# A change to a kernel

A Trainium2 kernel in raw Bass. Each change is traced through the code before it is run; then its result is given, and at the end why.

## The inputs

The reference program's inputs, by name, type and shape:

~~~text
dense_ctx: float32 [2048, 16]
ids: int32 [2048, 32]
tbl_0: float32 [125000, 16]
tbl_1: float32 [12500, 16]
tbl_2: float32 [1000, 16]
tbl_3: float32 [1250, 16]
tbl_4: float32 [12500, 16]
tbl_5: float32 [1000, 16]
tbl_6: float32 [1250, 16]
tbl_7: float32 [12500, 16]
tbl_8: float32 [1250, 16]
tbl_9: float32 [12500, 16]
tbl_10: float32 [1250, 16]
tbl_11: float32 [1250, 16]
tbl_12: float32 [1250, 16]
tbl_13: float32 [125000, 16]
tbl_14: float32 [1250, 16]
tbl_15: float32 [12500, 16]
tbl_16: float32 [12500, 16]
tbl_17: float32 [125000, 16]
tbl_18: float32 [12500, 16]
tbl_19: float32 [1250, 16]
tbl_20: float32 [1000, 16]
tbl_21: float32 [12500, 16]
tbl_22: float32 [1000, 16]
tbl_23: float32 [125000, 16]
tbl_24: float32 [12500, 16]
tbl_25: float32 [125000, 16]
tbl_26: float32 [12500, 16]
tbl_27: float32 [1250, 16]
tbl_28: float32 [12500, 16]
tbl_29: float32 [1000, 16]
tbl_30: float32 [125000, 16]
tbl_31: float32 [125000, 16]
W_top1: float32 [208, 512]
b_top1: float32 [512]
W_top2: float32 [512, 256]
b_top2: float32 [256]
W_top3: float32 [256, 1]
L0_rec_W0: float32 [32, 32, 64]
L0_rec_W1: float32 [32, 64, 64]
L0_rec_W2: float32 [32, 64, 64]
~~~

## The kernel

This version passes the check below. Lines that stand in the diff are not repeated here, as marked.

~~~python
import concourse.bass as bass
from concourse import mybir
from contextlib import ExitStack
F32 = mybir.dt.float32
I32 = mybir.dt.int32
ALU = mybir.AluOpType
ACT = mybir.ActivationFunctionType
AX = mybir.AxisListType
P = 128
B, M, D, H = 2048, 32, 16, 64
NLAYER = 3
TILES = B // P
STEPS = 2 * TILES
CH = 512
DC = CH // P
COLS = 2 * CH
QUAD = 32
FB = 8
WIN = 8
ROWS = P + FB
ROWS_DMAS = 5
DRAM_STEPS = 4
A_TILES = 4
B_TILES = WIN - A_TILES
GROUPS = ((0, 2), (2, 2))
NA, NB_ = 3, 2
POOL_TILES = {1: (0, 2), 2: (4, 4)}
POOL_SLOT = {1: 4, 2: 0}
SLOT_TILES = 2
NSLOT = 4
SLOTS = {0: (("c", 0, 2), ("c", 2, 2)),
# ... lines 32 to 41 stand in the diff
for _s in range(STEPS + 1):
    ORDER += [(1, _s)] if _s < STEPS else []
    ORDER += [(0, _s + 1)] if 1 <= _s < STEPS - 1 else []
    ORDER += [(2, _s - 1)] if _s >= 1 else []
RUN = {run: n for n, run in enumerate(ORDER)}
FIRST_SLOT = {run: sum(len(SLOTS[layer]) for layer, _ in ORDER[:n]) for n, run in enumerate(ORDER)}
def x_slots_end(layer, s):
    return FIRST_SLOT[layer, s] + X_SLOTS
# ... lines 50 to 60 stand in the diff
def cin(nc, dense_t, ids, tables, w_top1, b_top1, w_top2, b_top2, w_top3, w0_pair, w0_swap,
        w0_own, w1, w2, rows_dram, z_dram, out):
    ctx = ExitStack()
    with ctx:
        def sb(name, shape, dt=F32):
            return ctx.enter_context(nc.sbuf_tensor(name, shape, dt))
        def ps(name, shape):
            return ctx.enter_context(nc.psum_tensor(name, shape, F32))
        def sem(name):
            return ctx.enter_context(nc.semaphore(name))
        ident = sb("ident", [P, P])
        ids_sb = sb("ids_sb", [P, IDS, M], I32)
        emb = [sb(f"emb{q}", [P, M, D]) for q in range(2)]
        x0t = sb("x0t", [H, 2, M // FB, P])
        partner = sb("partner", [P, 2, CH])
        squares = sb("squares", [M, 2, CH])
        rep_a = [sb(f"rep_a{n}", [P, A_TILES, COLS]) for n in range(NA)]
        rep_b = [sb(f"rep_b{n}", [P, B_TILES, COLS]) for n in range(NB_)]
        slots = [sb(f"slot{n}", [P, 2, SLOT_TILES, CH]) for n in range(NSLOT)]
        pool_prod = {layer: sb(f"pool_prod{layer}", [P, 2, n, CH]) for layer, (_, n) in POOL_TILES.items()}
        x_sb = {layer: sb(f"x_sb{layer}", [P, 2, CH]) for layer in (1, 2)}
        s_sb = {layer: sb(f"s_sb{layer}", [P, 2, CH]) for layer in (1, 2)}
        relu01 = sb("relu01", [P, P, D])
        relu2 = sb("relu2", [P, P, D])
        z01 = sb("z01", [P, P])
        z2 = sb("z2", [P, P])
        w0_sb = sb("w0_sb", [P, A_TILES, H])
        w0_own_sb = sb("w0_own_sb", [M, H])
        w12_sb = [sb(f"w{n}_sb", [P, 2 * WIN, H]) for n in (1, 2)]
        b1_sb = sb("b1_sb", [P, F1 // P])
        b2_sb = sb("b2_sb", [P, F2 // P])
        wt3 = sb("wt3", [P, F2 // P])
        w0_swap_sb = relu2[:, :, :].rearrange("p b d -> p (b d)")[:, 0:A_TILES * H]\
            .rearrange("p (t k) -> p t k", k=H)
        flat = [rep_a[n][:, :, :].rearrange("p a b -> p (a b)") for n in range(NA)]
        z_all = flat[2][:, 0:2 * B].rearrange("p (l n) -> p l n", l=2)
        flat_b = rep_b[0][:, :, :].rearrange("p a b -> p (a b)")
        wt1 = [flat_b[:, F1 * n:F1 * (n + 1)] for n in range(2)]
        wt2 = flat_b[:, 2 * F1:2 * F1 + 4 * F2].rearrange("p (t n) -> p t n", t=F1 // P)
        h1 = [flat[n // 2][:, 2 * B // 2 * (n % 2):2 * B // 2 * (n % 2 + 1)].rearrange("p (t c) -> p t c", t=F1 // P)
              for n in range(NB)]
        h2 = [pool_prod[2][:, :, :, :].rearrange("p c t n -> p (c t) n")[:, 2 * n:2 * n + 2, :] for n in range(NB)]
        y_sb = x_sb[1][:, 0, :]
        acc = [ps(f"acc{n}", [P, CH]) for n in range(2)]
# ... lines 105 to 117 stand in the diff
        rows_stored = [sem(f"rows_stored{n}") for n in range(2)]
        partner_in = sem("partner_in")
        partner_shown = sem("partner_shown")
        squared = sem("squared")
        rep_a_in = [[sem(f"rep_a{n}_in{g}") for g in range(len(GROUPS))] for n in range(NA)]
        rep_b_in = [[sem(f"rep_b{n}_in{g}") for g in range(len(GROUPS))] for n in range(NB_)]
        slot_full = sem("slot_full")
        slot_used = sem("slot_used")
        pool_full = {layer: sem(f"pool_full{layer}") for layer in (1, 2)}
        pool_used = {layer: sem(f"pool_used{layer}") for layer in (1, 2)}
        x_kept = {layer: sem(f"x_kept{layer}") for layer in (1, 2)}
        s_kept = {layer: sem(f"s_kept{layer}") for layer in (1, 2)}
        x_ready = {layer: sem(f"x_ready{layer}") for layer in (1, 2)}
        s_ready = {layer: sem(f"s_ready{layer}") for layer in (1, 2)}
        relu01_kept = [sem(f"relu{layer}_kept") for layer in range(2)]
        relu2_kept = sem("relu2_kept")
        z01_summed = sem("z01_summed")
        z2_summed = sem("z2_summed")
        z01_stored = sem("z01_stored")
        z2_stored = sem("z2_stored")
        mlp_in = sem("mlp_in")
        wt2_in = sem("wt2_in")
        z_early_in = sem("z_early_in")
        z_late_in = sem("z_late_in")
        mlp_full = sem("mlp_full")
        mlp_out = sem("mlp_out")
        y_stored = sem("y_stored")
        block = ctx.enter_context(nc.Block())
        def rep_tiles(s, t, n):
            if t < A_TILES:
                return rep_a[s % NA][:, t:t + n, :].rearrange("p t (c n) -> p c t n", c=2)
            return rep_b[s % NB_][:, t - A_TILES:t - A_TILES + n, :].rearrange("p t (c n) -> p c t n", c=2)
        def partner_rows(s, lo, hi, shift):
            return bass.AP(tensor=rows_dram.tensor,
                           offset=(ROWS * (s % DRAM_STEPS) + QUAD * lo + FB - shift) * COLS,
                           ap=[[QUAD * COLS, hi - lo], [COLS, FB], [1, COLS]])
        @block.sync
        def _(sp):
            def load_ids(i):
                if i >= IDS:
                    sp.wait_ge(gathered[i % 2], 16 * M * ((i - IDS) // 2 + 1))
                sp.dma_start(ids_sb[:, i % IDS, :], ids[bass.ts(i, P), :]).then_inc(ids_in[i % IDS], 16)
# ... lines 160 to 166 stand in the diff
                sp.wait_ge(x0t_ready, s // 2 + 1)
                of = x0t[:, s % 2, :, :]
                for n in range(QUAD // FB):
                    sp.dma_start(bass.AP(tensor=rows_dram.tensor,
                                         offset=(ROWS * (s % DRAM_STEPS) + FB * n) * COLS,
                                         ap=[[P, H], [QUAD * COLS, M // FB], [1, P]]), of).then_inc(rows_stored[s % 2], 16)
                sp.dma_start(bass.AP(tensor=rows_dram.tensor, offset=(ROWS * (s % DRAM_STEPS) + P) * COLS,
                                     ap=[[P, H], [1, P]]), of[:, 0, :]).then_inc(rows_stored[s % 2], 16)
            def windows(s, t, n):
                return bass.AP(tensor=rows_dram.tensor, offset=(ROWS * (s % DRAM_STEPS) + t) * COLS,
# ... lines 177 to 182 stand in the diff
                    sp.dma_start(rep_b[s % NB_][:, t:t + n, :], windows(s, A_TILES + t, n))\
# ... lines 184 to 196 stand in the diff
            def store_z2(j):
                sp.wait_ge(z2_summed, j + 1)
                for half in range(2):
                    sp.dma_start(z_dram[1, 0:H, bass.ts(2 * j + half, P)], z2[H * half:H * half + H, :])\
                        .then_inc(z2_stored, 16)
            for i in range(IDS):
                load_ids(i)
            sp.dma_start(w0_sb[:, :, :], w0_pair).then_inc(w0_in, 16)
            sp.dma_start(w0_swap_sb, w0_swap).then_inc(w0_in, 16)
            sp.dma_start(w0_own_sb[:, :], w0_own).then_inc(w0_in, 16)
            for n, w in enumerate((w1, w2)):
                sp.dma_start(w12_sb[n][:, :, :], w).then_inc(weights_in, 16)
            sp.dma_start(b1_sb[:, :], b_top1.rearrange("(t p) -> p t", p=P),
                         allow_slow_non_contiguous=True).then_inc(weights_in, 16)
            sp.dma_start(b2_sb[:, :], b_top2.rearrange("(t p) -> p t", p=P),
# ... lines 212 to 250 stand in the diff
            sp.wait_ge(z01_stored, 16 * early // P)
            sp.wait_ge(z2_stored, 16 * early // P)
            sp.dma_start(z_all[:, 0, 0:early], z_dram[0, :, 0:early]).then_inc(z_early_in, 16)
            sp.dma_start(z_all[0:H, 1, 0:early], z_dram[1, 0:H, 0:early]).then_inc(z_early_in, 16)
            sp.wait_ge(slot_full, x_slots_end(2, STEPS - 2))
            sp.wait_ge(pool_full[2], STEPS - 1)
            sp.dma_start(wt1[0], w_top1[0:2 * H, :]).then_inc(mlp_in, 16)
            sp.dma_start(wt1[1][0:H + D, :], w_top1[2 * H:, :]).then_inc(mlp_in, 16)
            sp.dma_start(wt2, w_top2.rearrange("(t p) n -> p t n", p=P)).then_inc(wt2_in, 16)
            store_z01(TILES - 1)
            sp.wait_ge(z01_stored, 16 * TILES)
            sp.dma_start(z_all[:, 0, early:], z_dram[0, :, early:]).then_inc(z_late_in, 16)
            store_z2(TILES // 2 - 1)
            sp.wait_ge(z2_stored, 16 * TILES)
            sp.dma_start(z_all[0:H, 1, early:], z_dram[1, 0:H, early:]).then_inc(z_late_in, 16)
            sp.wait_ge(mlp_out, NB * (F1 // P + F2 // P) + 1)
            sp.dma_start(out.rearrange("(n c) o -> n (c o)", c=CH), y_sb[0:P:P // NB, :]).then_inc(y_stored, 16)
            sp.wait_ge(y_stored, 16)
        @block.gpsimd
        def _(pool):
            def gather(i, ms):
# ... lines 272 to 277 stand in the diff
                        bass.IndirectOffsetOnAxis(ap=ids_sb[:, i % IDS, m:m + 1], axis=0),
                    ).then_inc(gathered[i % 2], 16)
            def gather_half(n):
                if n < 2 * TILES:
                    gather(n // 2, range(M // 2 * (n % 2), M // 2 * (n % 2 + 1)))
            def products(layer, s):
                t, n = POOL_TILES[layer]
                if layer == 1:
                    pool.wait_ge(rep_a_in[s % NA][0], 16 * (s // NA + 1))
                else:
                    for g in range(len(GROUPS)):
                        pool.wait_ge(rep_b_in[s % NB_][g], 16 * (s // NB_ + 1))
                pool.wait_ge(s_kept[layer], s + 1)
                if s > 0:
                    pool.wait_ge(pool_used[layer], s)
                nc.gpsimd.tensor_tensor(
                    pool_prod[layer][:, :, :, :],
                    s_sb[layer][:, :, :].unsqueeze(2).broadcast_to([P, 2, n, CH]),
                    rep_tiles(s, t, n), ALU.mult).then_inc(pool_full[layer], 1)
            nc.gpsimd.memset(ident[:, :], 0.0).then_inc(ident_made, 1)
            pool.wait_ge(ident_made, 1)
# ... lines 299 to 312 stand in the diff
                n = FIRST_SLOT[layer, s] + k
                of, t, width = SLOTS[layer][k]
                if n >= NSLOT:
# ... lines 316 to 321 stand in the diff
                    if layer == 1 and t >= A_TILES:
                        dve.wait_ge(rep_b_in[s % NB_][(t - A_TILES) // 2], 16 * (s // NB_ + 1))
                    dve.wait_ge(x_ready[layer], s + 1)
                    x = x_ps
                else:
                    dve.wait_ge(s_ready[layer], s + 1)
                    x = s_ps
                nc.vector.tensor_tensor(slots[n % NSLOT][:, :, 0:width, :],
                                        x[:, :, :].unsqueeze(2).broadcast_to([P, 2, width, CH]),
                                        rep_tiles(s, t, width), ALU.mult).then_inc(slot_full, 1)
            def sum01(i):
                dve.wait_ge(relu01_kept[0], 2 * i + 2)
                dve.wait_ge(relu01_kept[1], 2 * i + 2)
                if i > 0:
                    dve.wait_ge(z01_stored, 16 * i)
                nc.vector.tensor_reduce(z01[:, :], relu01[:, :, :], AX.X, ALU.add).then_inc(z01_summed, 1)
            def sum2(j):
                dve.wait_ge(relu2_kept, 4 * j + 4)
# ... lines 340 to 345 stand in the diff
                for k in range(len(SLOTS[0])):
                    product(0, s, k)
            for s in range(STEPS + 1):
                if s < STEPS:
                    for k in range(X_SLOTS):
                        product(1, s, k)
                if s % 2 == 0 and s >= 2:
                    sum01(s // 2 - 1)
                if s % 4 == 1 and s >= 5:
                    sum2((s - 5) // 4)
                if s < STEPS:
                    for k in range(X_SLOTS, len(SLOTS[1])):
                        product(1, s, k)
                if 1 <= s < STEPS - 1:
                    for k in range(len(SLOTS[0])):
                        product(0, s + 1, k)
                if s >= 1:
                    for k in range(len(SLOTS[2])):
                        product(2, s - 1, k)
            sum2(TILES // 2 - 1)
        @block.tensor
# ... lines 367 to 373 stand in the diff
                    for half in range(2):
# ... lines 375 to 380 stand in the diff
                                            start=start, stop=stop)
                return last
            def take_bank(layer, s):
                n = RUN[layer, s]
                if n >= 2:
                    earlier, at = ORDER[n - 2]
                    if earlier < 2:
                        pe.wait_ge(x_kept[earlier + 1], at + 1)
# ... lines 389 to 395 stand in the diff
                if layer == 0:
                    pe.wait_ge(squared, s + 1)
# ... lines 398 to 405 stand in the diff
                        for j in range(n):
                            last = pair_tile(bank, weights[:, WIN + tp + j, :], pool_prod[layer][:, :, j, :],
                                             first, False)
                            first = False
                        last.then_inc(pool_used[layer], 1)
                    at = FIRST_SLOT[layer, s] + k
                    pe.wait_ge(slot_full, at + 1)
                    for j in range(width):
                        w = t + j + (WIN if of == "s" else 0)
                        last = pair_tile(bank, weights[:, w, :], slots[at % NSLOT][:, :, j, :], first,
                                         (k, j) == (len(SLOTS[layer]) - 1, width - 1))
# ... lines 417 to 434 stand in the diff
            nbank = len(mlp_banks)
            for n in range(NB):
                cols = slice(CH * n, CH * (n + 1))
                if n == NB - 1:
                    pe.wait_ge(z_late_in, 32)
                for t in range(F1 // P):
                    if u >= nbank:
                        pe.wait_ge(mlp_out, u - nbank + 1)
                    nc.tensor.matmul(mlp_banks[u % nbank], wt1[0][:, P * t:P * (t + 1)], z_all[:, 0, cols],
                                     start=True, stop=False)
                    nc.tensor.matmul(mlp_banks[u % nbank], wt1[1][0:H + D, P * t:P * (t + 1)],
                                     z_all[0:H + D, 1, cols], start=False, stop=True).then_inc(mlp_full, 1)
                    u += 1
            pe.wait_ge(wt2_in, 16)
            for n in range(NB):
                for t in range(F2 // P):
                    pe.wait_ge(mlp_out, max(u - nbank + 1, (n + 1) * (F1 // P)))
                    for q in range(F1 // P):
                        last = nc.tensor.matmul(mlp_banks[u % nbank], wt2[:, q, P * t:P * (t + 1)], h1[n][:, q, :],
                                                start=(q == 0), stop=(q == F1 // P - 1))
                    last.then_inc(mlp_full, 1)
                    u += 1
            pe.wait_ge(mlp_out, u)
            for q in range(F2 // P):
                for n in range(NB):
                    last = nc.tensor.matmul(mlp_banks[0][32 * n:32 * n + 1, :], wt3[:, q:q + 1],
                                            h2[n][:, q, :], start=(q == 0), stop=(q == F2 // P - 1))
            last.then_inc(mlp_full, 1)
        @block.scalar
        def _(act):
            def take_x0t(i):
                act.wait_ge(transposed, i + 1)
                if i > 0:
                    for half in range(2):
# ... lines 469 to 490 stand in the diff
                    act.wait_ge(relu01_kept[layer - 1], s)
                bank = acc[RUN[layer - 1, s] % 2]
                for c in range(2):
                    for half in range(2):
                        last = nc.scalar.activation(x_sb[layer][H * half:H * half + H, c, :],
                                                    bank[H * c:H * c + H, :], ACT.Relu)
                last.then_inc(x_kept[layer], 1)
            def keep_s(layer, s):
                act.wait_ge(x_kept[layer], s + 1)
                if s > 0:
                    act.wait_ge(pool_full[layer], s)
                    act.wait_ge(s_ready[layer], s)
                for quad in range(P // QUAD):
                    of = QUAD * (quad ^ 1)
                    last = nc.scalar.activation(s_sb[layer][QUAD * quad:QUAD * (quad + 1), :, :],
                                                x_sb[layer][of:of + QUAD, :, :], ACT.Copy)
                last.then_inc(s_kept[layer], 1)
            def show_x(layer, s, after):
                act.wait_ge(x_kept[layer], s + 1)
                if after is not None:
                    act.wait_ge(slot_full, x_slots_end(*after))
                nc.scalar.activation(x_ps[:, :, :], x_sb[layer][:, :, :], ACT.Copy).then_inc(x_ready[layer], 1)
            def show_s(layer, s, after):
                act.wait_ge(s_kept[layer], s + 1)
                if after is not None:
                    act.wait_ge(slot_full, slots_end(*after))
# ... lines 517 to 522 stand in the diff
                nc.scalar.activation(
                    relu01[H * layer:H * layer + H, :, d:d + 2 * DC].rearrange("k b d -> k d b"),
                    x_sb[layer + 1][0:H, :, :].rearrange("k c (d b) -> k (c d) b", d=DC), ACT.Copy)\
                    .then_inc(relu01_kept[layer], 1)
            def keep_relu2(s):
                half = s // 2 % 2
                act.wait_ge(slot_used, slots_end(2, s))
                if s % 4 == 0 and s > 0:
                    act.wait_ge(z2_summed, s // 4)
                elif s == 0:
                    act.wait_ge(w0_summed, 1)
                bank = acc[RUN[2, s] % 2]
                for c in range(2):
                    d = (2 * (s % 2) + c) * DC
                    last = nc.scalar.activation(
# ... lines 538 to 574 stand in the diff
                show_x(2, s - 1, (1, s) if s < STEPS else (2, s - 2))
                if s < STEPS:
                    keep_relu01(0, s)
# ... lines 578 to 592 stand in the diff
            keep_relu2(STEPS - 1)
            act.wait_ge(weights_in, 16 * 5)
            act.wait_ge(pool_used[2], STEPS)
            u = 0
            for bias, hidden, width in ((b1_sb, h1, F1), (b2_sb, h2, F2)):
                for n in range(NB):
                    for t in range(width // P):
                        act.wait_ge(mlp_full, u + 1)
                        nc.scalar.activation(hidden[n][:, t, :], mlp_banks[u % len(mlp_banks)], ACT.Relu,
                                             bias=bias[:, t:t + 1]).then_inc(mlp_out, 1)
                        u += 1
            act.wait_ge(mlp_full, u + 1)
            for n in range(NB):
                last = nc.scalar.activation(y_sb[32 * n:32 * n + 1, :], mlp_banks[0][32 * n:32 * n + 1, :], ACT.Copy)
            last.then_inc(mlp_out, 1)
def kernel(**inputs):
    import numpy as np
    import concourse.bacc as bacc
    from concourse import mybir as mb
    from concourse.bass_utils import run_bass_kernel_spmd
    w0 = np.asarray(inputs["L0_rec_W0"])
    window = row_field(np.arange(P)[:, None] + np.arange(WIN)[None, :])
    mine = row_field(partner_row(np.arange(P)))
    first, both = {}, np.zeros((P, A_TILES, 2), np.int64)
    zero = np.concatenate([w0.reshape(M * M, H), np.zeros((1, H), w0.dtype)])
    for t in range(A_TILES):
        for p in range(P):
            a, b = int(mine[p]), int(window[p, t])
            seen = first.setdefault((min(a, b), max(a, b)), (p, t)) != (p, t)
            both[p, t] = (M * M, M * M) if seen else (M * a + b, M * b + a)
    as_is = np.broadcast_to(np.arange(P)[:, None] % H, window.shape)
    swapped = (as_is + QUAD) % H
    windows = np.concatenate([window, window], axis=1)
    of = np.concatenate([as_is, swapped], axis=1)
    named = {
        "dense_t": np.ascontiguousarray(np.asarray(inputs["dense_ctx"]).T),
        "ids": np.ascontiguousarray(inputs["ids"]),
        **{f"tbl_{n}": np.ascontiguousarray(inputs[f"tbl_{n}"]) for n in range(M)},
        **{k: np.ascontiguousarray(inputs[k]) for k in ("W_top1", "b_top1", "W_top2", "b_top2", "W_top3")},
        "w0_pair": np.ascontiguousarray(zero[both[:, :, 0]]),
        "w0_swap": np.ascontiguousarray(zero[both[:, :, 1]]),
        "w0_own": np.ascontiguousarray(w0[mine[0:M], mine[0:M]]),
        "W1": np.ascontiguousarray(np.asarray(inputs["L0_rec_W1"])[windows, of]),
        "W2": np.ascontiguousarray(np.asarray(inputs["L0_rec_W2"])[windows, of]),
    }
    nc = bacc.Bacc("TRN2", target_bir_lowering=False, num_devices=1)
    args = {k: nc.dram_tensor(f"in_{k}", a.shape, mb.dt.from_np(a.dtype), kind="ExternalInput").ap()
            for k, a in named.items()}
    rows_dram = nc.dram_tensor("rows_dram", (DRAM_STEPS, ROWS, COLS), mb.dt.float32, kind="Internal").ap()
    z_dram = nc.dram_tensor("z_dram", (2, P, B), mb.dt.float32, kind="Internal").ap()
    out = nc.dram_tensor("out_y", (B, 1), mb.dt.float32, kind="ExternalOutput").ap()
    cin(nc, args["dense_t"], args["ids"], [args[f"tbl_{n}"] for n in range(M)], args["W_top1"],
        args["b_top1"], args["W_top2"], args["b_top2"], args["W_top3"], args["w0_pair"], args["w0_swap"],
        args["w0_own"], args["W1"], args["W2"], rows_dram, z_dram, out)
    r = run_bass_kernel_spmd(nc, [{f"in_{k}": a for k, a in named.items()}], core_ids=[0])
    return r.results[0]["out_y"]
~~~

## The check

Each version is built for the chip and then run in the instruction-level simulator with its race detector on. The run must end, and the outputs must be finite and agree with the reference within bounds. A version can fail by a data race, a semaphore race, a deadlock, NaN or inf, wrong values, a read of memory that it has not written, or a refusal by the build. The simulator fills memory that was never written with NaN and refuses most reads of bytes that still belong to an earlier tile.

## Change 1, to the kernel above

~~~diff
--- before.py
+++ after.py
@@ -32,10 +32,9 @@
          1: (("x", 0, 2), ("x", 2, 2), ("x", 4, 2), ("x", 6, 2), ("s", 2, 2), ("s", 4, 2), ("s", 6, 2)),
          2: (("x", 0, 2), ("x", 2, 2), ("x", 4, 2), ("x", 6, 2), ("s", 0, 2), ("s", 2, 2))}
 X_SLOTS = 4
-TR_SLOT = {1: 5, 2: 2}
-TURN = {0: 1, 2: 2, **{s: (s + 3) // 2 for s in range(3, STEPS - 4, 2)}}
+TURN_IN_FIRST = {1: (1, 2), 3: (2, 2)}
+TURN_IN_SECOND = {s: (s // 2 + 1, 4) for s in range(4, STEPS - 2, 2)}
 IDS = 4
-FIRST_ON_ACT = 4
 F1, F2 = 512, 256
 NB = B // CH
 ORDER = [(0, 0), (0, 1)]
@@ -50,11 +49,13 @@
 def slots_end(layer, s):
     return FIRST_SLOT[layer, s] + len(SLOTS[layer])
 def turned(s):
-    return 1 + sum(at < s for at in TURN)
+    return 1 + sum(at <= s for at in TURN_IN_FIRST) + sum(at < s for at in TURN_IN_SECOND)
 def row_field(r):
     return r % FB + FB * (r // QUAD % (M // FB))
 PARTNER_BLOCKS = tuple((g, lo, hi, shift) for g in range(P // QUAD)
                        for lo, hi, shift in ((0, g, 0), (g, P // QUAD, 1)) if lo < hi)
+PICKS = ROWS + P
+SECOND_TILE_LEAD = 22
 def partner_row(p):
     g, i, u = p // QUAD, p // FB % (QUAD // FB), p % FB
     return QUAD * i + FB + u - (i >= g)
@@ -105,13 +106,21 @@
         x_ps = ps("x_ps", [P, 2, CH])
         s_ps = ps("s_ps", [P, 2, CH])
         tr = ps("tr", [P, 2, CH])
-        partner_ps = [s_ps if s == 1 else tr for s in range(STEPS)]
+        partner_ps = [s_ps if s == 0 else tr for s in range(STEPS)]
+        partner_total = [16 * len(PARTNER_BLOCKS) * max(0, s - 1) for s in range(STEPS)]
+        fields = [of[0:M, :, :] for of in (x_sb[2], s_sb[2])]
+        picks = relu01[0:M, :, :].rearrange("p b d -> p (b d)")[:, 0:PICKS]
+        tile_banks = [x_ps, tr]
         mlp_banks = [bank[:, c, :] for bank in (tr, x_ps, s_ps) for c in range(2)]
         ids_in = [sem(f"ids_in{n}") for n in range(IDS)]
         weights_in = sem("weights_in")
         w0_in = sem("w0_in")
         w0_summed = sem("w0_summed")
         ident_made = sem("ident_made")
+        picks_made = sem("picks_made")
+        fields_turned = sem("fields_turned")
+        fields_kept = sem("fields_kept")
+        tile_shown = sem("tile_shown")
         gathered = [sem(f"gathered{q}") for q in range(2)]
         transposed = sem("transposed")
         x0t_ready = sem("x0t_ready")
@@ -160,7 +169,8 @@
             def store_rows(s):
                 if s >= DRAM_STEPS:
                     at = s - DRAM_STEPS
-                    sp.wait_ge(partner_in, 16 * len(PARTNER_BLOCKS) * (at + 1))
+                    if at >= 2:
+                        sp.wait_ge(partner_in, partner_total[at])
                     for g in range(len(GROUPS)):
                         sp.wait_ge(rep_a_in[at % NA][g], 16 * (at // NA + 1))
                         sp.wait_ge(rep_b_in[at % NB_][g], 16 * (at // NB_ + 1))
@@ -177,6 +187,8 @@
                                ap=[[COLS, P], [COLS, n], [1, COLS]])
             def load_a(s, g):
                 t, n = GROUPS[g]
+                if s >= NA:
+                    sp.wait_ge(slot_full, x_slots_end(2, s - NA) + g + 1)
                 sp.dma_start(rep_a[s % NA][:, t:t + n, :], windows(s, t, n)).then_inc(rep_a_in[s % NA][g], 16)
             def load_b(s):
                 for g, (t, n) in enumerate(GROUPS):
@@ -184,13 +196,20 @@
                         .then_inc(rep_b_in[s % NB_][g], 16)
             def load_partner(s):
                 sp.wait_ge(rows_stored[s % 2], 16 * ROWS_DMAS * (s // 2 + 1))
-                if s > 0:
+                if s > 2:
                     sp.wait_ge(partner_shown, s)
                     sp.wait_ge(squared, s)
-                for g, lo, hi, shift in PARTNER_BLOCKS if s > 0 else PARTNER_BLOCKS[FIRST_ON_ACT:]:
+                for g, lo, hi, shift in PARTNER_BLOCKS:
                     sp.dma_start(partner[QUAD * g + FB * lo:QUAD * g + FB * hi, :, :]
                                  .rearrange("p c n -> p (c n)"), partner_rows(s, lo, hi, shift))\
                         .then_inc(partner_in, 16)
+            def turned_rows(i):
+                store_rows(2 * i)
+                sp.wait_ge(rows_stored[0], 16 * ROWS_DMAS * (i + 1))
+                for g in range(len(GROUPS)):
+                    load_a(2 * i, g)
+                load_partner(2 * i)
+                store_rows(2 * i + 1)
             def store_z01(i):
                 sp.wait_ge(z01_summed, i + 1)
                 sp.dma_start(z_dram[0, :, bass.ts(i, P)], z01[:, :]).then_inc(z01_stored, 16)
@@ -212,39 +231,33 @@
                          allow_slow_non_contiguous=True).then_inc(weights_in, 16)
             sp.dma_start(wt3[:, :], w_top3.rearrange("(t p) o -> p (t o)", p=P),
                          allow_slow_non_contiguous=True).then_inc(weights_in, 16)
+            store_rows(1)
             store_rows(0)
-            load_partner(0)
-            for g in range(len(GROUPS)):
-                load_a(0, g)
-            store_rows(1)
             sp.wait_ge(rows_stored[1], 16 * ROWS_DMAS)
             for g in range(len(GROUPS)):
                 load_a(1, g)
+            sp.wait_ge(rows_stored[0], 16 * ROWS_DMAS)
             for s in range(2):
                 load_b(s)
-            for s in range(STEPS - 1):
-                if s >= 3 and s + 2 < STEPS:
+            for s in range(1, STEPS - 1):
+                if s in TURN_IN_FIRST:
+                    turned_rows(TURN_IN_FIRST[s][0])
+                if s % 2 == 1 and s + 2 < STEPS:
                     load_partner(s + 2)
-                if s % 2 == 0 and s >= 2:
+                if s % 2 == 0:
                     store_z01(s // 2 - 1)
                 if s % 4 == 1 and s >= 5:
                     store_z2((s - 5) // 4)
-                if s in TURN:
-                    store_rows(2 * TURN[s])
-                    store_rows(2 * TURN[s] + 1)
-                if s < 3:
-                    load_partner(s + 2)
-                if s >= 1:
-                    sp.wait_ge(slot_full, x_slots_end(2, s - 1))
-                    sp.wait_ge(pool_full[2], s)
-                    load_b(s + 1)
-                if s + 2 < STEPS:
+                sp.wait_ge(slot_full, x_slots_end(2, s - 1))
+                sp.wait_ge(pool_full[2], s)
+                load_b(s + 1)
+                if s in TURN_IN_SECOND:
+                    turned_rows(TURN_IN_SECOND[s][0])
+                elif s % 2 == 1 and s + 2 < STEPS:
                     for g in range(len(GROUPS)):
-                        if s >= 1:
-                            sp.wait_ge(slot_full, x_slots_end(2, s - 1) + g + 1)
                         load_a(s + 2, g)
-                if s % 2 == 0 and s // 2 + IDS < TILES:
-                    load_ids(s // 2 + IDS)
+                if s % 2 == 0 and s // 2 - 1 + IDS < TILES:
+                    load_ids(s // 2 - 1 + IDS)
             sp.wait_ge(slot_full, slots_end(2, STEPS - 3))
             sp.dma_start(z_all[H:H + D, 1, :], dense_t).then_inc(mlp_in, 16)
             early = 3 * CH
@@ -272,6 +285,8 @@
                 pool.wait_ge(ids_in[i % IDS], 16 * (i // IDS + 1))
                 if i >= 2:
                     pool.wait_ge(transposed, i - 1)
+                if i == 2:
+                    pool.wait_ge(fields_turned, 2)
                 for m in ms:
                     nc.gpsimd.indirect_dma_start(
                         emb[i % 2][:, m, :], None, tables[m][:, :],
@@ -299,14 +314,14 @@
             nc.gpsimd.affine_select(out=ident[:, :], in_=ident[:, :], compare_op=ALU.not_equal, fill=1.0,
                                     base=0, pattern=[[-1, P]], channel_multiplier=1).then_inc(ident_made, 1)
             gather(0, range(M))
-            gather(1, range(M))
+            gather(1, range(SECOND_TILE_LEAD))
             products(1, 0)
-            gather_half(4)
+            gather(1, range(SECOND_TILE_LEAD, M))
             for s in range(STEPS):
                 if s + 1 < STEPS:
                     products(1, s + 1)
                 products(2, s)
-                gather_half(s + 5)
+                gather_half(s + 4)
         @block.vector
         def _(dve):
             def product(layer, s, k):
@@ -316,6 +331,8 @@
                     dve.wait_ge(slot_used, n - NSLOT + 1)
                 if of == "c":
                     dve.wait_ge(partner_shown, s + 1)
+                    if s < 2:
+                        dve.wait_ge(squared, s + 1)
                     dve.wait_ge(rep_a_in[s % NA][k], 16 * (s // NA + 1))
                     x = partner_ps[s]
                 elif of == "x":
@@ -340,6 +357,19 @@
                 if j > 0:
                     dve.wait_ge(z2_stored, 32 * j)
                 nc.vector.tensor_reduce(z2[:, :], relu2[:, :, :], AX.X, ALU.add).then_inc(z2_summed, 1)
+            def copy_pick(of, at, n):
+                nc.vector.tensor_copy(picks[:, of:of + n], ident[0:M, at:at + n]).then_inc(picks_made, 1)
+            dve.wait_ge(ident_made, 2)
+            nc.vector.tensor_copy(picks[:, 0:P].rearrange("p (j n u) -> p j n u", j=M // FB, u=FB),
+                                  ident[0:M, 0:M].rearrange("p (j u) -> p j u", u=FB).unsqueeze(2)
+                                  .broadcast_to([M, M // FB, QUAD // FB, FB])).then_inc(picks_made, 1)
+            copy_pick(P, 0, FB)
+            for g, lo, hi, shift in PARTNER_BLOCKS:
+                for i in range(lo, hi):
+                    at = ROWS + QUAD * g + FB * i
+                    copy_pick(at + shift, FB * i, FB - shift)
+                    if shift:
+                        copy_pick(at, FB * i + FB - 1, 1)
             dve.wait_ge(w0_in, 16 * 3)
             nc.vector.tensor_tensor(w0_sb[:, :, :], w0_sb[:, :, :], w0_swap_sb, ALU.add).then_inc(w0_summed, 1)
             for s in range(2):
@@ -367,7 +397,7 @@
         def _(pe):
             def transpose(i, after):
                 pe.wait_ge(gathered[i % 2], 16 * M * (i // 2 + 1))
-                if after is not None:
+                if i > 0:
                     pe.wait_ge(slot_full, slots_end(0, after))
                 of = emb[i % 2][:, :, :].rearrange("p m d -> p (m d)")
                 for j in range(M // FB):
@@ -375,6 +405,17 @@
                         last = nc.tensor.transpose(tr[0:H, half, P * j:P * (j + 1)],
                                                    of[:, P * j + half:P * (j + 1):2], ident[:, :])
                 last.then_inc(transposed, 1)
+            def turn_fields(half, banks):
+                of = emb[0][:, :, :].rearrange("p m d -> p (m d)")
+                for k in range(D // 2):
+                    last = nc.tensor.transpose(banks[k // DC][0:M, P * (k % DC):P * (k % DC + 1)],
+                                               of[:, 2 * k + half:M * D:D], ident[:, :])
+                last.then_inc(fields_turned, 1)
+            def pick(half, at, bank):
+                for c in range(2):
+                    last = nc.tensor.matmul(bank[:, c, :], picks[:, at:at + P], fields[half][:, c, :],
+                                            start=True, stop=True)
+                return last
             def pair_tile(bank, weight, moving, start, stop):
                 for c in range(2):
                     last = nc.tensor.matmul(bank[H * c:H * c + H, :], weight, moving[:, c, :],
@@ -389,7 +430,7 @@
                     else:
                         pe.wait_ge(relu2_kept, at + 1)
                 return acc[n % 2]
-            def layer_of(layer, s, turn=None, after=None):
+            def layer_of(layer, s, turn=(None, None), after=0):
                 bank = take_bank(layer, s)
                 weights = w12_sb[layer - 1] if layer else w0_sb
                 first = True
@@ -398,8 +439,8 @@
                     pair_tile(bank, w0_own_sb[:, :], squares, True, False)
                     first = False
                 for k, (of, t, width) in enumerate(SLOTS[layer]):
-                    if turn is not None and k == TR_SLOT[layer]:
-                        transpose(turn, after)
+                    if k == turn[1]:
+                        transpose(turn[0], after)
                     if layer and k == POOL_SLOT[layer]:
                         tp, n = POOL_TILES[layer]
                         pe.wait_ge(pool_full[layer], s + 1)
@@ -417,18 +458,33 @@
                         first = False
                     last.then_inc(slot_used, 1)
             pe.wait_ge(ident_made, 2)
-            transpose(0, None)
+            pe.wait_ge(gathered[0], 16 * M)
+            turn_fields(0, [x_ps[:, c, :] for c in range(2)])
+            transpose(0, 0)
+            pe.wait_ge(picks_made, 2 + M // FB * (P // QUAD) + sum(hi - lo for _, lo, hi, shift in PARTNER_BLOCKS if shift))
+            pe.wait_ge(fields_kept, 2)
+            pick(0, ROWS, s_ps).then_inc(partner_shown, 1)
+            pick(0, 0, tile_banks[0]).then_inc(tile_shown, 1)
+            pe.wait_ge(x0t_ready, 1)
+            pick(0, 1, tile_banks[1]).then_inc(tile_shown, 1)
+            turn_fields(1, acc)
+            for t in range(2, A_TILES):
+                pe.wait_ge(rep_a_in[0][0], 8 * (t - 1))
+                pick(0, t, tile_banks[t % 2]).then_inc(tile_shown, 1)
+            pe.wait_ge(fields_kept, 4)
+            pe.wait_ge(rep_a_in[0][1], 16)
+            pick(1, ROWS, tr).then_inc(partner_shown, 1)
             pe.wait_ge(w0_summed, 1)
             layer_of(0, 0)
             layer_of(0, 1)
             pe.wait_ge(weights_in, 16 * 5)
             for s in range(STEPS + 1):
                 if s < STEPS:
-                    layer_of(1, s, TURN[0] if s == 0 else None, 0)
+                    layer_of(1, s, TURN_IN_FIRST.get(s, (None, None)), s)
                 if 1 <= s < STEPS - 1:
                     layer_of(0, s + 1)
                 if s >= 1:
-                    layer_of(2, s - 1, TURN.get(s), s + 1)
+                    layer_of(2, s - 1, TURN_IN_SECOND.get(s, (None, None)), s + 1)
             pe.wait_ge(mlp_in, 16 * 3)
             pe.wait_ge(z_early_in, 32)
             u = 0
@@ -469,22 +525,34 @@
                         act.wait_ge(rows_stored[half], 16 * ROWS_DMAS * i)
                 nc.scalar.activation(x0t[:, :, :, :].rearrange("p h j b -> p h (j b)"), tr[0:H, :, :], ACT.Copy)\
                     .then_inc(x0t_ready, 1)
+            def keep_fields(half, banks):
+                act.wait_ge(fields_turned, half + 1)
+                for c, bank in enumerate(banks):
+                    nc.scalar.activation(fields[half][:, c, :], bank[0:M, :], ACT.Copy).then_inc(fields_kept, 1)
+            def keep_tile(t):
+                act.wait_ge(tile_shown, t + 1)
+                nc.scalar.activation(rep_a[0][:, t, :], tile_banks[t % 2][:, :, :].rearrange("p c n -> p (c n)"),
+                                     ACT.Copy).then_inc(rep_a_in[0][t // 2], 8)
             def show_partner(s):
-                act.wait_ge(partner_in, 16 * len(PARTNER_BLOCKS) * (s + 1))
-                if s != 1:
-                    act.wait_ge(x0t_ready, turned(s - 1))
-                if s >= 2:
-                    act.wait_ge(slot_full, slots_end(0, 0 if s == 2 else s - 1))
+                act.wait_ge(partner_in, partner_total[s])
+                act.wait_ge(x0t_ready, turned(s - 1))
+                act.wait_ge(slot_full, slots_end(0, s - 1))
                 nc.scalar.activation(partner_ps[s][:, :, :], partner[:, :, :], ACT.Copy).then_inc(partner_shown, 1)
             def square(s):
-                act.wait_ge(partner_in, 16 * len(PARTNER_BLOCKS) * (s + 1))
+                if s < 2:
+                    act.wait_ge(partner_shown, s + 1)
+                else:
+                    act.wait_ge(partner_in, partner_total[s])
                 if s >= 1:
                     act.wait_ge(slot_used, FIRST_SLOT[0, s - 1] + 1)
-                nc.scalar.activation(squares[:, :, :], partner[0:M, :, :], ACT.Square).then_inc(squared, 1)
+                nc.scalar.activation(squares[:, :, :], partner_ps[s][0:M, :, :] if s < 2 else partner[0:M, :, :],
+                                     ACT.Square).then_inc(squared, 1)
             def keep_x(layer, s):
                 act.wait_ge(slot_used, slots_end(layer - 1, s))
                 if layer == 2:
                     act.wait_ge(pool_used[1], s + 1)
+                if layer == 2 and s == 0:
+                    act.wait_ge(partner_shown, 2)
                 if s > 0:
                     act.wait_ge(x_ready[layer], s)
                     act.wait_ge(s_kept[layer], s)
@@ -517,6 +585,8 @@
                 nc.scalar.activation(s_ps[:, :, :], s_sb[layer][:, :, :], ACT.Copy).then_inc(s_ready[layer], 1)
             def keep_relu01(layer, s):
                 act.wait_ge(x_kept[layer + 1], s + 1)
+                if layer == 0 and s == 0:
+                    act.wait_ge(partner_shown, 2)
                 if layer == 0 and s % 2 == 0 and s > 0:
                     act.wait_ge(z01_summed, s // 2)
                 d = 2 * (s % 2) * DC
@@ -538,37 +608,33 @@
                         relu2[H * half:H * half + H, :, d:d + DC].rearrange("k b d -> k d b"),
                         bank[H * c:H * c + H, :].rearrange("k (d b) -> k d b", d=DC), ACT.Relu)
                 last.then_inc(relu2_kept, 1)
+            keep_fields(0, [x_ps[:, c, :] for c in range(2)])
             take_x0t(0)
-            act.wait_ge(rows_stored[0], 16 * ROWS_DMAS)
-            for g, lo, hi, shift in PARTNER_BLOCKS[0:FIRST_ON_ACT]:
-                act.dma_start(partner[QUAD * g + FB * lo:QUAD * g + FB * hi, :, :].rearrange("p c n -> p (c n)"),
-                              partner_rows(0, lo, hi, shift)).then_inc(partner_in, 16)
-            show_partner(0)
             square(0)
-            act.wait_ge(rows_stored[1], 16 * ROWS_DMAS)
-            act.wait_ge(partner_shown, 1)
-            act.wait_ge(squared, 1)
-            for g, lo, hi, shift in PARTNER_BLOCKS:
-                act.dma_start(partner[QUAD * g + FB * lo:QUAD * g + FB * hi, :, :].rearrange("p c n -> p (c n)"),
-                              partner_rows(1, lo, hi, shift)).then_inc(partner_in, 16)
-            show_partner(1)
+            keep_tile(0)
+            keep_tile(1)
+            keep_fields(1, acc)
+            keep_tile(2)
+            keep_tile(3)
             square(1)
             keep_x(1, 0)
             show_x(1, 0, None)
             keep_s(1, 0)
+            show_s(1, 0, (0, 0))
+            keep_x(1, 1)
             keep_relu01(0, 0)
-            show_s(1, 0, (0, 1))
-            keep_x(1, 1)
             keep_s(1, 1)
+            show_x(1, 1, (1, 0))
+            show_s(1, 1, (1, 0))
+            keep_x(2, 0)
             take_x0t(1)
-            show_x(1, 1, (1, 0))
-            keep_x(2, 0)
             keep_s(2, 0)
             keep_relu01(1, 0)
-            show_s(1, 1, (1, 0))
             for s in range(1, STEPS + 1):
                 if s >= 2:
                     keep_relu2(s - 2)
+                if s > 1 and s in TURN_IN_FIRST:
+                    take_x0t(TURN_IN_FIRST[s][0])
                 if s + 1 < STEPS:
                     show_partner(s + 1)
                     square(s + 1)
@@ -578,15 +644,14 @@
                 show_s(2, s - 1, (1, s) if s < STEPS else (2, s - 2))
                 if s < STEPS:
                     keep_x(2, s)
+                    keep_s(2, s)
                 if s + 1 < STEPS:
                     keep_x(1, s + 1)
                     keep_s(1, s + 1)
-                if s in TURN:
-                    take_x0t(TURN[s])
-                if s + 1 < STEPS:
                     show_x(1, s + 1, (2, s - 1))
+                if s in TURN_IN_SECOND:
+                    take_x0t(TURN_IN_SECOND[s][0])
                 if s < STEPS:
-                    keep_s(2, s)
                     keep_relu01(1, s)
                 if s + 1 < STEPS:
                     show_s(1, s + 1, (2, s - 1))
~~~

### Trace

1. Hunks in order.
 - Constants: `TR_SLOT`, `TURN` and `FIRST_ON_ACT` give way to `TURN_IN_FIRST` {1:(1,2), 3:(2,2)} and `TURN_IN_SECOND` {4:(3,4) ... 28:(15,4)}.
 - `turned`, `PICKS` = 264, `SECOND_TILE_LEAD` = 22.
 - Names: `partner_ps`, `partner_total`, `fields` in x_sb[2]/s_sb[2], `picks` in relu01, `tile_banks`, four semaphores.
 - SP: `store_rows`, `load_a`, `load_partner`, `turned_rows`, the prologue and loop; load_a(0) and the partner loads for steps 0 and 1 disappear.
 - Pool: a wait on `fields_turned`, gathers one half-slot later.
 - DVE: a `squared` wait, pick copies into relu01.
 - PE: `turn_fields`, `pick`, placement of transposes, prologue.
 - ACT: `keep_fields`, `keep_tile`, `show_partner`, `square`, extra waits, reordered prologue and loop.

2. Pick contents. Row 32j+8n+u of rows_dram holds field 8j+u. The first copy places ident columns (j,u), broadcast over n, at column 32j+8n+u, which agrees; columns 128..135 hold fields 0..7, as the extra row DMA does. For a shifted partner block, row 32i+7+u means field 8i+7 at u=0 and 8i+u-1 afterwards; `copy_pick(at + shift, FB * i, FB - shift)` and `copy_pick(at, FB * i + FB - 1, 1)` give exactly that. Count: 2 + 16 + (4+3+2+1) = 28, equal to PE's wait expression 2 + 4*4 + 10.

3. Field layout. `of[:, 2*k+half:M*D:D]` gives 32 columns for each k, transposed to [32,128] in bank k//4. Columns are d'*128+b, the row layout of rows_dram. The matmul has K=32, M=128, N=512 into one bank, within the one-bank output limit.

4. PSUM in the start phase. x_ps is turned into, read by `keep_fields(0, ...)` and reused after `fields_kept` 2. tr is read by take_x0t(0), then written after `x0t_ready` 1. Tile 2 into x_ps waits for 8, tile 3 into tr for 16, and the partner pick into tr for `rep_a_in[0][1]` 16. acc is reused by layer_of(0,0) after `fields_kept` 4. Do DVE and ACT read s_ps together in square(0)? `dve.wait_ge(squared, s + 1)` keeps them apart.

5. Are the overlays overwritten early? picks in relu01 are guarded by `partner_shown` 2 in keep_relu01(0,0). fields are guarded by the same wait in keep_x(2,0), and keep_s(2,0) follows that. emb[0] is guarded by `pool.wait_ge(fields_turned, 2)` at i == 2.

6. rep_a_in[0][g] now rises by 8 twice on ACT, then by 16 through DMA for step 3. Step 3's wait is 32, which matches. The Trainium skill's overview states that compute semaphores increment by 1, and its DMA page asks for a dedicated semaphore that is 0 at first DMA use; neither says that the builder or simulator refuses otherwise. This stays a small risk.

7. SP counts. PARTNER_BLOCKS has 7 entries. partner_total is 0, 0, 112, 224 for steps 0..3. Loads are issued in the order 2, 3, 4, 5, 6. load_partner(3) waits `partner_shown` 3 and `squared` 3, met by show_partner(2) and square(2). Rows for step 3 are waited for in load_partner(3) before load_a(3). At s=4, turned_rows(3) runs store_rows(6) with at=2: 112, rep_a_in[2] 16, rep_b_in[0] 32, all issued earlier. At s=28, i=15 stores rows 30 and 31; s=29 loads step 31.

8. Transposes. PE at s=1 waits slots_end(0,1) and turns tile 1; show_partner(2) waits turned(1)=2. At s=3, turned(3)=3 and ACT takes tile 2 before show_partner(4). At s=4 the transpose waits slots_end(0,5), whose partner was shown with turned(4)=3; show_partner(6) waits turned(5)=4. Tile 3's halves are gathered at pool s=2 and 3. These counts close.

9. ACT start, followed in program order. keep_fields(0), take_x0t(0), square(0), keep_tile(0), keep_tile(1), keep_fields(1), keep_tile(2) and keep_tile(3) each find their PE producer already reachable. square(1) waits slot_used 1, from layer_of(0,0), whose first product needs only partner_shown 1, squared 1 and rep_a_in[0][0] 16. keep_x(1,0), show_x(1,0,None) and keep_s(1,0) then run, and show_s(1,0,(0,0)) waits only for product(0,0).

10. The next calls have been exchanged:
 ```
 show_s(1, 0, (0, 0))
 keep_x(1, 1)
 keep_relu01(0, 0)
 ```
 Before, keep_relu01(0,0) preceded keep_x(1,1). Does keep_x(1,1) destroy step 0 of x_sb[1], which keep_relu01(0,0) still has to read through `x_sb[layer + 1]`? keep_x carries a guard. Under `if s > 0:` it waits x_ready[layer] and s_kept[layer], and the immediately following line is `act.wait_ge(relu01_kept[layer - 1], s)`. With layer=1, s=1 that is relu01_kept[0] >= 1.

11. Who raises relu01_kept[0]? In keep_relu01, `.then_inc(relu01_kept[layer], 1)` with layer=0; the first call is keep_relu01(0,0), on the same ACT stream directly after keep_x(1,1). No other printed increment exists: DVE's sum01 only waits on it. The relevant omitted ranges in ACT are already shown in the diff's hunks. ACT therefore waits at zero for an instruction behind its own wait.

12. Consequences. x_kept[1] stops at 1. PE passes layer_of(1,0), whose bank needs x_kept[1] >= 1, and then stops in take_bank(1,1), whose earlier run (0,1) needs x_kept[1] >= 2. `transpose(1)` is never reached, so x0t_ready stays at 1 and SP stops in store_rows(2). Pool stops on s_kept[1] >= 2 in products(1,1). Nothing external can release ACT.

13. Do loop calls repeat the inversion? keep_relu01(0,s) stands before keep_x(1,s+1), and keep_relu01(1,s) at the end of trip s stands before keep_x(2,s+1). The fault is confined to the prologue.

14. Weighing. Pick arithmetic, banks, row counts and transposes close. The increment by 8 is an uncertain risk at build. The self-wait of ACT on relu01_kept[0] is certain on every schedule and comes before any output. The guard stops the overwrite, so the forecast is a hang rather than wrong values.

Verdict before the run: it deadlocks (chance of passing: 3 in 100).

### Result

The version deadlocked.

~~~text
DeadlockException: Deadlock detected!
simulate(): machine quiescent with 10 timeline(s) still parked — deadlock:
  Core 0: ACT waits for an instruction of its own.
  Core 0: ACT is stuck at I-8003 (Activation, kernel.py:563): relu0_kept (Sem145) is 0 and must be >= 1. ACT I-8009 (Activation, kernel.py:593) would add 1, but comes 5 instructions after this wait, on the same engine; 31 more instructions would add to it.
  Core 0: PL is stuck at I-1258 (EventSemaphore, just before kernel.py:308): s_kept1 (Sem139) is 1 and must be >= 2. ACT I-8016 (Activation, kernel.py:573) would add 1, but comes 10 instructions after I-8003, where ACT is stuck; 30 more instructions would add to it.
  Core 0: SP is stuck at I-85 (DMACopy, kernel.py:180): x0t_ready (Sem115) is 1 and must be >= 2. ACT I-8033 (Activation, kernel.py:526) would add 1, but comes 21 instructions after I-8003, where ACT is stuck; 14 more instructions would add to it.
  Core 0: DVE is stuck at I-3015 (TensorTensor, kernel.py:346): x_ready1 (Sem141) is 1 and must be >= 2. ACT I-8019 (Activation, kernel.py:580) would add 1, but comes 12 instructions after I-8003, where ACT is stuck; 30 more instructions would add to 
~~~

## Trying a fix

Steps 10 and 11 already found it: ACT's I-8003 is `keep_x(1, 1)` waiting for `relu0_kept` >= 1, and I-8009, five instructions later, is `keep_relu01(0, 0)`. The repair must put that reader first, keeping the guard. The loop's calls are already in this order.

~~~diff
--- before.py
+++ after.py
@@ -622,6 +622,6 @@
             keep_s(1, 0)
             show_s(1, 0, (0, 0))
+            keep_relu01(0, 0)
             keep_x(1, 1)
-            keep_relu01(0, 0)
             keep_s(1, 1)
             show_x(1, 1, (1, 0))
~~~

`keep_relu01(0, 0)` needs `x_kept[1]` 1 and `partner_shown` 2, both reached before `layer_of(0, 1)`, so it can run first and release `keep_x(1, 1)`. SP, Pool and DVE then follow. No count changes. The risk is a fault hidden behind the prologue, such as a race on `rep_a_in[0]`, raised by ACT and then by DMA, or in the moved transposes; their printed counts close, so a pass is likely. Chance of passing: 84 in 100.

The patched version passed the check.

The run confirms that this exchange clears the deadlock and exposes no second fault; on a chip the patched version was not run. The patch cures: the guard stays, and only `keep_x(1, 1)` ahead of `keep_relu01(0, 0)` is given up. The forecast's "both reached before `layer_of(0, 1)`" is false for `x_kept[1]`: `keep_x(1, 0)` follows run (0, 0), and nothing orders it before run (0, 1).

## Why change 1 failed

The deciding rule is in the code: one engine's calls run in program order, so a wait cannot be met by an increment that stands behind it. The Trainium skill's PSUM page states that ScalarE's queue is strict FIFO. Before the change, `keep_relu01(0, 0)` followed `keep_s(1, 0)` and so preceded `keep_x(1, 1)`, and the guard was met. A chip would hang too (not run).

The trace in hindsight. The forecast before the run was right, by the real cause. Steps 10 and 11 decided it, and step 12 names the SP and Pool stops that the message reports; its PE stop is likely, as the printed message does not show PE.

Step 9 is false in "waits only for product(0,0)": `show_s` also waits for `s_kept[1]` >= 1, and `slots_end(0, 0)` is 2, the two products of run (0, 0). Both come without the cycle, so the finding stands.

Step 1 is false in listing the partner loads for step 1 among those that disappear from SP: before the change ACT issued them, with `partner_rows(1, lo, hi, shift)`. The finding does not rest on this.

Step 6's doubt about increments of 8: the failing version was built and simulated with them, and the patched version keeps them and passes. Whether a chip accepts them is not run.

To carry over. When calls on one engine are reordered, expand each helper's guards with its actual arguments and check that each wait's count can be reached without an increment that stands behind that wait on the same in-order stream.
